# A change to a kernel

A Trainium2 kernel in Tile for eight cores. Each change is traced through the code before it is run; then its result is given, and at the end why.

## The inputs

From the reference program:

~~~python
kernel_name = 'mk_adj_preln_d2_adj_r2_c30c23'
~~~

The reference program's inputs, by name, type and shape, before any split over the cores:

~~~text
x: bfloat16 [8, 1024, 128]
adj: bfloat16 [1024, 1024]
L0_gnn_W: bfloat16 [128, 128]
L0_gnn_b_lin: bfloat16 [128]
L0_gnn_b: bfloat16 [128]
L1_gnn_Wc: bfloat16 [128, 128]
L1_gnn_bc: bfloat16 [128]
L1_gnn_g1: bfloat16 [128]
L1_gnn_be1: bfloat16 [128]
L1_gnn_Wq: bfloat16 [128, 128]
L1_gnn_Wk: bfloat16 [128, 128]
L1_gnn_Wv: bfloat16 [128, 128]
L1_gnn_Wo: bfloat16 [128, 128]
L1_gnn_bo: bfloat16 [128]
L1_gnn_g2: bfloat16 [128]
L1_gnn_be2: bfloat16 [128]
L1_gnn_W1: bfloat16 [128, 256]
L1_gnn_b1: bfloat16 [256]
L1_gnn_W2: bfloat16 [256, 128]
L1_gnn_b2: bfloat16 [128]
L1_gnn_g3: bfloat16 [128]
L1_gnn_be3: bfloat16 [128]
~~~

## The kernel

This version passes the check below.

~~~python
from concourse import bass, mybir
from concourse.masks import make_identity
from concourse.libnrt import ArmIdentity
from concourse.replica_groups import get_dma_mask_from_physical
BF = mybir.dt.bfloat16
F32 = mybir.dt.float32
I32 = mybir.dt.int32
AF = mybir.ActivationFunctionType
ALU = mybir.AluOpType
P = 128
NT = 8
N = 1024
D = 128
H = 4
EPS = 1e-5
L0_SHIFT = 50.0
CHEB_STEPS = 4
RHO = 0.6
WARM = 11
LAG = 4
REP = 32
POOL_MASKS = (8, 13, 18, 23)
CHUNKS = ((0, 4), (4, 2), (6, 2))
def input_shard_spec():
    return {"x": (("core_a", "core_b", "hbm"), None, None)}
def kernel(tc, ins, outs):
    nc = tc.nc
    out = outs[0]
    with (
        tc.tile_pool(name="const", bufs=1) as cp,
        tc.tile_pool(name="work", bufs=2) as wp,
        tc.tile_pool(name="prob", bufs=8) as pp,
        tc.tile_pool(name="small", bufs=4) as sp,
        tc.tile_pool(name="psS", bufs=2, space=bass.MemoryType.PSUM) as psS,
        tc.tile_pool(name="psB", bufs=3, space=bass.MemoryType.PSUM) as psB,
        tc.tile_pool(name="psE", bufs=1, space=bass.MemoryType.PSUM) as psE,
    ):
        def S_ps(dt=F32):
            return psS.tile([P, 1024], dt, name="ps_s", tag="s")
        def S_1(shape, dt=F32):
            return S_ps(dt)[:, 0 : shape[1]]
        def B_ps(shape=(P, 512), dt=F32):
            return psB.tile(list(shape), dt, name="ps_b", tag="b")
        def E_ps(shape=(P, 512), dt=F32):
            return psE.tile(list(shape), dt, name="ps_e", tag="e")
        def const(name, shape, dt=BF):
            return cp.tile(list(shape), dt, name=name)
        x_sb = const("x_sb", [P, NT, D])
        for c, (t0, nb) in enumerate(CHUNKS):
            eng = nc.scalar if c == 0 else nc.sync
            eng.dma_start(out=x_sb[:, t0 : t0 + nb], in_=ins["x"][0, t0 * P : (t0 + nb) * P].rearrange("(p t) d -> p t d", t=nb))
        nc.scalar.preload_act_table_set("natural_log_exp_and_others")
        ident = const("ident", [P, P])
        make_identity(nc, ident[:])
        ones = const("ones", [P, P])
        nc.vector.memset(ones[:], 1.0)
        wide = const("wide", [P, 512])
        nc.vector.memset(wide[:], 0.0)
        ps = E_ps()
        for _ in range(WARM):
            nc.tensor.matmul(ps[:], lhsT=ones[:], rhs=wide[:], start=True, stop=True)
        def keep_warm(ps, n):
            for _ in range(n):
                nc.tensor.matmul(ps[:, 0:512], lhsT=ones[:], rhs=wide[:], start=True, stop=True)
        W0 = const("W0", [P, D])
        nc.sync.dma_start(out=W0[:], in_=ins["L0_gnn_W"][:, :])
        def col(name, key):
            n = ins[key].shape[0] // P
            raw = const(name + "_raw", [P, n])
            nc.sync.dma_start(out=raw[:], in_=ins[key][:].rearrange("(t p) -> p t", p=P))
            t = const(name, [P, n], F32)
            nc.gpsimd.tensor_copy(out=t[:], in_=raw[:])
            return t
        def row(name, key):
            t = const(name, [P, D])
            nc.sync.dma_start(out=t[:], in_=ins[key][:].partition_broadcast(P))
            return t
        A = const("A", [P, NT, N])
        for t in range(NT):
            nc.sync.dma_start(out=A[:, t], in_=ins["adj"][t * P : (t + 1) * P, :])
            if t == 0:
                blin_c = col("blin_c", "L0_gnn_b_lin")
        blin_r = row("blin_r", "L0_gnn_b_lin")
        b_r = row("b_r", "L0_gnn_b")
        wts = {}
        for k in ("Wc", "Wq", "Wk", "Wv", "Wo"):
            wts[k] = const(k, [P, D])
            nc.sync.dma_start(out=wts[k][:], in_=ins["L1_gnn_" + k][:, :])
        bc_r = row("bc_r", "L1_gnn_bc")
        g1c = col("g1c", "L1_gnn_g1")
        be1c = col("be1c", "L1_gnn_be1")
        bo_c = col("bo_c", "L1_gnn_bo")
        g2c = col("g2c", "L1_gnn_g2")
        be2c = col("be2c", "L1_gnn_be2")
        W1 = const("W1", [P, 256])
        nc.sync.dma_start(out=W1[:], in_=ins["L1_gnn_W1"][:, :])
        W2 = const("W2", [P, 2, D])
        nc.sync.dma_start(out=W2[:], in_=ins["L1_gnn_W2"][:, :].rearrange("(t p) d -> p t d", p=P))
        b1c = col("b1c", "L1_gnn_b1")
        b2_r = row("b2_r", "L1_gnn_b2")
        g3_r = row("g3_r", "L1_gnn_g3")
        be3_r = row("be3_r", "L1_gnn_be3")
        onesf = const("onesf", [P, P], F32)
        nc.vector.memset(onesf[:], 1.0)
        mhalf = const("mhalf", [P, NT], F32)
        nc.vector.memset(mhalf[:], -0.5)
        sh_t = const("sh_t", [P, 1], F32)
        nc.vector.memset(sh_t[:], -L0_SHIFT)
        eps_t = const("eps_t", [P, 1], F32)
        nc.vector.memset(eps_t[:], EPS)
        def rsqrt_newton(r, var, nt):
            def t(name, dt=F32):
                return sp.tile([P, nt], dt, name=name, tag=f"{name}{nt}")
            ve = t("ve")
            nc.vector.tensor_scalar(out=ve[:], in0=var, scalar1=EPS, scalar2=None, op0=ALU.add)
            half = t("half", I32)
            nc.vector.tensor_scalar(out=half[:], in0=ve[:].bitcast(I32), scalar1=1, scalar2=None, op0=ALU.arith_shift_right)
            guess = t("guess", I32)
            nc.vector.tensor_scalar(out=guess[:], in0=half[:], scalar1=-1.0, scalar2=float(0x5F3759DF), op0=ALU.mult, op1=ALU.add)
            cur = guess[:].bitcast(F32)
            for k in range(3):
                sq = t("sq")
                nc.vector.tensor_tensor(out=sq[:], in0=cur, in1=cur, op=ALU.mult)
                w = t("w")
                nc.vector.scalar_tensor_tensor(out=w[:], in0=sq[:], scalar=-0.5, in1=ve[:], op0=ALU.mult, op1=ALU.mult)
                nxt = r if k == 2 else t("nxt")
                nc.vector.scalar_tensor_tensor(out=nxt[:], in0=w[:], scalar=1.5, in1=cur, op0=ALU.add, op1=ALU.mult)
                cur = nxt[:]
        def ln(dst, src, nt, rstd="act", sides=None):
            st = sp.tile([P, nt, 6], F32, name="st", tag=f"st{nt}")
            mv = sp.tile([P, nt, 2], F32, name="mv", tag=f"mv{nt}")
            for t in range(nt):
                nc.vector.bn_stats(out=st[:, t], in_=src(t))
            for t in range(nt):
                nc.vector.bn_aggr(out=mv[:, t], in_=st[:, t])
            r = sp.tile([P, nt], F32, name="r", tag=f"r{nt}")
            if rstd == "act":
                lv = sp.tile([P, nt], F32, name="lv", tag=f"lv{nt}")
                nc.scalar.activation(out=lv[:], in_=mv[:, :, 1], func=AF.Ln, bias=eps_t[:])
                nc.scalar.activation(out=r[:], in_=lv[:], func=AF.Exp, scale=-0.5)
            elif rstd == "newton":
                rsqrt_newton(r, mv[:, :, 1], nt)
            else:
                ve = sp.tile([P, nt], F32, name="ve", tag=f"ve{nt}")
                nc.vector.tensor_scalar(out=ve[:], in0=mv[:, :, 1], scalar1=EPS, scalar2=None, op0=ALU.add)
                nc.gpsimd.tensor_tensor(out=r[:], in0=ve[:], in1=mhalf[:, 0:nt], op=ALU.pow)
            sides = sides or (nc.vector,) * nt
            if nc.scalar in sides:
                nmr = sp.tile([P, nt], F32, name="nmr", tag=f"nmr{nt}")
                nc.vector.scalar_tensor_tensor(out=nmr[:], in0=mv[:, :, 0], scalar=-1.0, in1=r[:], op0=ALU.mult, op1=ALU.mult)
            for t in range(nt):
                if sides[t] is nc.scalar:
                    nc.scalar.activation(out=dst(t), in_=src(t), func=AF.Identity, scale=r[:, t : t + 1], bias=nmr[:, t : t + 1])
                else:
                    sides[t].tensor_scalar(out=dst(t), in0=src(t), scalar1=mv[:, t, 0:1], scalar2=r[:, t : t + 1],
                                           op0=ALU.subtract, op1=ALU.mult)
        def transposes(src, nt):
            ps = S_ps(BF)
            for t in range(nt):
                nc.tensor.transpose(ps[:, t * P : (t + 1) * P], src(t), ident[:])
            return ps[:, 0 : nt * P]
        def relu_to_cols(dst, ps, t0, nb, eng):
            o = dst[:, t0 * P : (t0 + nb) * P].rearrange("d (p t) -> d t p", t=nb)
            i = ps.rearrange("d (t p) -> d t p", t=nb)
            if eng is nc.scalar:
                nc.scalar.activation(out=o, in_=i, func=AF.Relu)
            else:
                nc.vector.tensor_scalar(out=o, in0=i, scalar1=0.0, scalar2=None, op0=ALU.max)
        sched = tc.manual_schedule(engines={mybir.EngineType.PE})
        sched.__enter__()
        xz = const("xz", [P, NT, D])
        xrT = const("xrT", [P, N])
        hT = [const(f"hT{k}", [P, 512]) for k in range(2)]
        V0 = const("V0", [P, NT, 129])
        nc.gpsimd.memset(V0[:, :, 128:129], 1.0)
        AT = const("AT", [P, NT, N])
        S = const("S", [P, NT, N])
        e = const("e", [P, NT])
        E = const("E", [P, NT, P])
        En = const("En", [P, NT, P])
        cs = const("cs", [P, 2], F32)
        mu4 = const("four_mu", [P, 1], F32)
        xb = const("xb", [P, NT, D], F32)
        y = const("y", [P, NT, D], F32)
        def transpose_A(t):
            ps = B_ps((P, N), BF)
            for j in range(NT):
                nc.tensor.transpose(ps[:, j * P : (j + 1) * P], A[:, t, j * P : (j + 1) * P], ident[:])
            src = ps[:].rearrange("p (j i) -> p j i", j=NT)
            dst = AT[:, :, t * P : (t + 1) * P]
            if t in (1, 4):
                nc.scalar.activation(out=dst, in_=src, func=AF.Copy)
            else:
                nc.vector.tensor_copy(out=dst, in_=src)
        def column_sums(t):
            for j in range(NT):
                nc.tensor.matmul(dps[:, 1, j], lhsT=A[:, t, j * P : (j + 1) * P], rhs=ones[:, 0:REP],
                                 start=(t == 0 and j == 0), stop=(t == NT - 1), skip_group_check=True)
        def row_sums(t):
            for j in range(NT):
                nc.tensor.matmul(dps[:, 0, t], lhsT=AT[:, j, t * P : (t + 1) * P], rhs=ones[:, 0:REP],
                                 start=False, stop=(j == NT - 1), skip_group_check=True)
        pes = []
        def l0_scores(m):
            ps = S_ps()
            for hf in range(2):
                nc.tensor.matmul(ps[:, hf * 512 : hf * 512 + 512], lhsT=hT[m // 4][:, (m % 4) * P : (m % 4 + 1) * P],
                                 rhs=hT[hf][:], start=True, stop=True)
            pe = pp.tile([P, N], BF, name="pe", tag="pe")
            nc.scalar.activation(out=pe[:], in_=ps[:], func=AF.Exp, bias=sh_t[:])
            pes.append(pe)
        def colsum(V, w):
            ps = B_ps((P, w))
            for t in range(NT):
                nc.tensor.matmul(ps[:], lhsT=ones[:], rhs=V(t), start=(t == 0), stop=(t == NT - 1))
            return ps
        for t0 in (0, 4):
            ln(lambda t: xz[:, t0 + t], lambda t: x_sb[:, t0 + t], 4,
               sides=(nc.vector, nc.vector, nc.gpsimd, nc.scalar) if t0 == 0 else (nc.vector, nc.gpsimd, nc.vector, nc.scalar))
        dps = E_ps((P, 2, NT, REP))
        def take_A(t):
            transpose_A(t)
            column_sums(t)
        take_A(0)
        take_A(1)
        for k, (t0, nb) in enumerate(CHUNKS):
            relu_to_cols(xrT, transposes(lambda t: xz[:, t0 + t], nb), t0, nb, nc.scalar if k == 1 else nc.vector)
            if k == 0:
                take_A(2)
        take_A(3)
        ps = S_ps()
        for hf in range(2):
            nc.tensor.matmul(ps[:, hf * 512 : hf * 512 + 512], lhsT=W0[:], rhs=xrT[:, hf * 512 : hf * 512 + 512], start=True, stop=True)
        nc.scalar.activation(out=hT[0][:], in_=ps[:, 0:512], func=AF.Identity, bias=blin_c[:])
        nc.vector.tensor_scalar(out=hT[1][:], in0=ps[:, 512:], scalar1=blin_c[:], scalar2=None, op0=ALU.add)
        take_A(4)
        take_A(5)
        l0_scores(0)
        take_A(6)
        l0_scores(1)
        take_A(7)
        l0_scores(2)
        for hf in range(2):
            ps = B_ps()
            for t in range(4):
                nc.tensor.matmul(ps[:, t * P : (t + 1) * P], lhsT=xrT[:, (hf * 4 + t) * P : (hf * 4 + t + 1) * P], rhs=W0[:], start=True, stop=True)
            src = ps[:].rearrange("p (t d) -> p t d", t=4)
            if hf == 0:
                nc.vector.tensor_copy(out=V0[:, 0:4, 0:128], in_=src)
            else:
                nc.scalar.activation(out=V0[:, 4:8, 0:128], in_=src, func=AF.Copy)
        l0_scores(3)
        for t in range(NT):
            row_sums(t)
        vs0 = const("vs0", [P, 129])
        ps = colsum(lambda t: V0[:, t], 129)
        nc.scalar.activation(out=vs0[:], in_=ps[:], func=AF.Copy)
        bb = const("bb", [P, D], F32)
        nc.gpsimd.tensor_tensor(out=bb[:], in0=blin_r[:], in1=b_r[:], op=ALU.add)
        nc.gpsimd.tensor_tensor(out=xb[:], in0=x_sb[:], in1=bb[:].unsqueeze(1).broadcast_to([P, NT, D]), op=ALU.add)
        def matvec(v, M):
            ps = E_ps((P, NT, REP))
            for j in range(NT):
                for i in range(NT):
                    nc.tensor.matmul(ps[:, i], lhsT=M[:, j, i * P : (i + 1) * P], rhs=v[:, j : j + 1].broadcast_to([P, REP]),
                                     start=(j == 0 and i == 0), stop=(j == NT - 1), skip_group_check=True)
                if j == 3:
                    yield
            return ps[:, :, 0]
        def eig():
            with tc.high_priority():
                dsb = sp.tile([P, 2, NT], F32, name="dsb", tag="dsb")
                nc.vector.tensor_copy(out=dsb[:], in_=dps[:, :, :, 0])
                ub = sp.tile([P, NT], BF, name="ub", tag="ub")
                nc.vector.tensor_tensor(out=ub[:], in0=dsb[:, 0], in1=dsb[:, 1], op=ALU.add)
                nc.vector.tensor_scalar(out=e[:], in0=dsb[:, 0], scalar1=0.0, scalar2=None, op0=ALU.is_equal)
            yield
            with tc.high_priority():
                tot = E_ps((P, NT))
                nc.tensor.matmul(tot[:], lhsT=ones[:], rhs=ub[:], start=True, stop=True)
                tr = sp.tile([P, 1], F32, name="tr", tag="tr")
                nc.vector.tensor_reduce(out=tr[:], in_=tot[:], axis=mybir.AxisListType.X, op=ALU.add)
                nc.vector.tensor_scalar(out=tr[:], in0=tr[:], scalar1=RHO / N, scalar2=1e-6, op0=ALU.mult, op1=ALU.max)
                nc.vector.reciprocal(out=cs[:, 0:1], in_=tr[:])
                nc.vector.tensor_scalar(out=cs[:, 1:2], in0=cs[:, 0:1], scalar1=2.0, scalar2=None, op0=ALU.mult)
                v_prev = ones[:, 0:NT]
                v_cur = sp.tile([P, NT], BF, name="vk", tag="vk")
                nc.vector.tensor_scalar(out=v_cur[:], in0=ub[:], scalar1=cs[:, 0:1], scalar2=None, op0=ALU.mult)
            yield
            for k in range(CHEB_STEPS):
                with tc.high_priority():
                    u = yield from matvec(v_cur, S)
                    if k < CHEB_STEPS - 1:
                        v_new = sp.tile([P, NT], BF, name="vk", tag="vk")
                        nc.vector.scalar_tensor_tensor(out=v_new[:], in0=u, scalar=cs[:, 1:2], in1=v_prev, op0=ALU.mult, op1=ALU.subtract)
                        v_prev, v_cur = v_cur[:], v_new
                yield
            with tc.high_priority():
                pr = sp.tile([P, 3, NT], F32, name="pr", tag="pr")
                us = sp.tile([P, NT], F32, name="us", tag="us")
                nc.vector.tensor_copy(out=us[:], in_=u)
                nc.vector.tensor_tensor(out=pr[:, 0], in0=v_cur[:], in1=v_cur[:], op=ALU.mult)
                nc.vector.tensor_tensor(out=pr[:, 1], in0=us[:], in1=v_cur[:], op=ALU.mult)
                nc.vector.tensor_tensor(out=pr[:, 2], in0=us[:], in1=us[:], op=ALU.mult)
                dots = E_ps((P, 3 * NT))
                nc.tensor.matmul(dots[:], lhsT=onesf[:], rhs=pr[:].rearrange("p a b -> p (a b)"), start=True, stop=True)
                dd = const("dd", [P, 3], F32)
                nc.vector.tensor_reduce(out=dd[:], in_=dots[:].rearrange("p (a b) -> p a b", a=3), axis=mybir.AxisListType.X, op=ALU.add)
                mu = const("mu", [P, 2], F32)
                nc.vector.reciprocal(out=mu[:, 0:1], in_=dd[:, 0:1])
                nc.vector.tensor_scalar(out=mu[:, 0:1], in0=mu[:, 0:1], scalar1=dd[:, 1:2], scalar2=2e-8, op0=ALU.mult, op1=ALU.add)
                nc.vector.reciprocal(out=mu[:, 1:2], in_=mu[:, 0:1])
                nc.vector.tensor_scalar(out=mu4[:], in0=mu[:, 1:2], scalar1=4.0, scalar2=None, op0=ALU.mult)
        eg = eig()
        step = lambda: next(eg, None)
        step()
        l0_scores(4)
        step()
        l0_scores(5)
        def nat(t):
            t0, nb = next((a, b) for a, b in CHUNKS if a <= t < a + b)
            return bass.ds(t0 * P + t - t0, P, step=nb)
        av = [B_ps((P, 3 * 129)) for _ in range(3)]
        def av_slice(i):
            return av[i // 3][:, (i % 3) * 129 : (i % 3) * 129 + 129]
        def l0_mask(m):
            pm = pp.tile([P, N], BF, name="pm", tag="pm", bufs=4)
            nc.vector.tensor_tensor(out=pm[:], in0=pes[m][:], in1=AT[:, m], op=ALU.mult)
            return pm
        def l0_av(m, pm):
            for i in range(NT):
                nc.tensor.matmul(av_slice(i), lhsT=pm[:, nat(i)], rhs=V0[:, m],
                                 start=(m == 0 and i % 3 == 0), stop=False, skip_group_check=True)
        def add_S(t, eng):
            eng.tensor_tensor(out=S[:, t], in0=A[:, t], in1=AT[:, t], op=ALU.add)
        add_S(6, nc.gpsimd)
        add_S(7, nc.gpsimd)
        nc.gpsimd.tensor_tensor(out=E[:], in0=ident[:].unsqueeze(1).broadcast_to([P, NT, P]),
                                in1=e[:].unsqueeze(2).broadcast_to([P, NT, P]), op=ALU.mult)
        for t0, nb in CHUNKS:
            nc.gpsimd.tensor_copy(out=En[:, t0 : t0 + nb].rearrange("q t p -> q (t p)").rearrange("q (t p) -> q t p", t=nb),
                                  in_=E[:, t0 : t0 + nb].rearrange("q t p -> q (t p)").rearrange("q (p t) -> q t p", t=nb))
        add_S(0, nc.vector)
        add_S(1, nc.vector)
        pms = [l0_mask(0)]
        add_S(2, nc.vector)
        add_S(3, nc.vector)
        pms.append(l0_mask(1))
        add_S(4, nc.vector)
        add_S(5, nc.vector)
        l0_scores(6)
        l0_scores(7)
        for m in range(NT):
            l0_av(m, pms[m])
            if m + 2 < NT:
                pms.append(l0_mask(m + 2))
            if m in (3, 4):
                step()
        for i in range(NT):
            nc.tensor.matmul(av_slice(i), lhsT=En[:, i], rhs=vs0[:], start=False, stop=True, skip_group_check=True)
        step()
        rs = const("rs", [P, NT], F32)
        yz = const("yz", [P, NT, D])
        hxT = const("hxT", [P, N])
        G = const("G", [P, NT, D])
        Gb = const("Gb", [P, NT, D])
        for k in range(3):
            n = min(3, NT - 3 * k)
            nc.vector.reciprocal(out=rs[:, 3 * k : 3 * k + n],
                                 in_=av[k][:, 0 : n * 129].rearrange("p (t d) -> p t d", d=129)[:, :, 128])
        def y_ln(t0):
            for i in range(t0, t0 + 4):
                nc.vector.scalar_tensor_tensor(out=y[:, i], in0=av_slice(i)[:, 0:128], scalar=rs[:, i : i + 1], in1=xb[:, i],
                                               op0=ALU.mult, op1=ALU.add)
            ln(lambda t: yz[:, t0 + t], lambda t: y[:, t0 + t], 4, sides=(nc.scalar, nc.vector, nc.vector, nc.scalar))
        def y_cols(c):
            t0, nb = CHUNKS[c]
            if c == 0:
                ps = transposes(lambda t: yz[:, t0 + t], nb)
            else:
                ps = B_ps((P, nb * P), BF)
                for t in range(nb):
                    nc.tensor.transpose(ps[:, t * P : (t + 1) * P], yz[:, t0 + t], ident[:])
                ps = ps[:]
            relu_to_cols(hxT, ps, t0, nb, nc.scalar if c != 2 else nc.vector)
        def g_half(hf):
            h4 = slice(hf * 4, hf * 4 + 4)
            ps = S_ps()
            for t in range(4):
                nc.tensor.matmul(ps[:, t * P : (t + 1) * P], lhsT=hxT[:, (hf * 4 + t) * P : (hf * 4 + t + 1) * P], rhs=wts["Wc"][:], start=True, stop=True)
            src = ps[:, 0:512].rearrange("p (t d) -> p t d", t=4)
            if hf == 0:
                nc.scalar.activation(out=G[:, h4], in_=src, func=AF.Copy)
            else:
                nc.vector.tensor_copy(out=G[:, h4], in_=src)
            nc.gpsimd.tensor_tensor(out=Gb[:, h4], in0=G[:, h4], in1=bc_r[:].unsqueeze(1).broadcast_to([P, 4, D]), op=ALU.subtract)
        y_ln(0)
        step()
        step()
        step()
        y_ln(4)
        y_cols(0)
        step()
        g_half(0)
        warm = S_ps()
        keep_warm(warm, 4)
        y_cols(1)
        y_cols(2)
        step()
        keep_warm(warm, 2)
        g_half(1)
        keep_warm(warm, 2)
        for _ in eg:
            pass
        x1T = [const(f"x1T{k}", [P, 512]) for k in range(2)]
        x1b = [const(f"x1b{k}", [P, 512]) for k in range(2)]
        qT = [const(f"qT{k}", [P, 512]) for k in range(2)]
        kT = [const(f"kT{k}", [P, 512]) for k in range(2)]
        V = [const(f"V{k}", [P, 4, H, 33]) for k in range(2)]
        for k in range(2):
            nc.gpsimd.memset(V[k][:, :, :, 32:33], 1.0)
        vsum = const("vsum", [P, H * 33])
        vs_ps = []
        def x1_pre(hf):
            U = B_ps()
            for i in range(4):
                for t in range(NT):
                    nc.tensor.matmul(U[:, i * P : (i + 1) * P], lhsT=AT[:, t, (hf * 4 + i) * P : (hf * 4 + i + 1) * P], rhs=G[:, t],
                                     start=(t == 0), stop=(t == NT - 1))
            h = wp.tile([P, 4, D], F32, name="h", tag="h")
            nc.vector.scalar_tensor_tensor(out=h[:].rearrange("p t d -> p (t d)"), in0=U[:], scalar=mu4[:],
                                           in1=Gb[:, hf * 4 : hf * 4 + 4].rearrange("p t d -> p (t d)"), op0=ALU.mult, op1=ALU.subtract)
            z = wp.tile([P, 4, D], BF, name="z", tag="z")
            ln(lambda t: z[:, t], lambda t: h[:, t], 4, sides=(nc.vector, nc.scalar, nc.vector, nc.scalar) if hf == 0 else (nc.vector, nc.vector, nc.vector, nc.gpsimd))
            return z
        def x1_t(hf, z):
            sl = slice(hf * 512, hf * 512 + 512)
            zt = E_ps((P, 512), BF)
            for t in range(4):
                nc.tensor.transpose(zt[:, t * P : (t + 1) * P], z[:, t], ident[:])
            hr = wp.tile([P, 512], BF, name="hr", tag="hr")
            nc.scalar.activation(out=hr[:], in_=zt[:], func=AF.Relu, scale=g1c[:], bias=be1c[:])
            nc.vector.tensor_tensor(out=x1T[hf][:], in0=hr[:], in1=hxT[:, sl], op=ALU.add)
            nc.gpsimd.tensor_scalar(out=x1b[hf][:], in0=x1T[hf][:], scalar1=bo_c[:], scalar2=None, op0=ALU.add)
        def x1_qk(hf):
            ps = B_ps()
            nc.tensor.matmul(ps[:], lhsT=wts["Wk"][:], rhs=x1T[hf][:], start=True, stop=True)
            nc.scalar.activation(out=kT[hf][:], in_=ps[:], func=AF.Copy)
            ps = E_ps()
            nc.tensor.matmul(ps[:], lhsT=wts["Wq"][:], rhs=x1T[hf][:], start=True, stop=True)
            nc.vector.tensor_copy(out=qT[hf][:], in_=ps[:])
        def x1_v(hf):
            ps = B_ps()
            for t in range(4):
                nc.tensor.matmul(ps[:, t * P : (t + 1) * P], lhsT=x1T[hf][:, t * P : (t + 1) * P], rhs=wts["Wv"][:], start=True, stop=True)
            nc.vector.tensor_copy(out=V[hf][:, :, :, 0:32], in_=ps[:].rearrange("p (t h d) -> p t h d", t=4, h=H))
        scale = 1.0 / (32.0 ** 0.5)
        yb = const("yb", [P, NT, D], F32)
        every = [const(f"every{c}", [P, 8, nb * D]) for c, (_, nb) in enumerate(CHUNKS)]
        fin = [const(f"fin{c}", [P, nb * D]) for c, (_, nb) in enumerate(CHUNKS)]
        accs = {}
        groups = [(c, m0, g) for c, (t0, nb) in enumerate(CHUNKS) for m0 in range(0, NT, 4 // nb) for g in range(2)]
        def cols(tiles, t0, nb):
            return tiles[t0 // 4][:, (t0 % 4) * P : (t0 % 4 + nb) * P]
        def scores(i):
            c, m0, g = groups[i]
            t0, nb = CHUNKS[c]
            w, mg = nb * P, 4 // nb
            ps = S_ps()
            for k in range(mg):
                m = m0 + k
                for h in (2 * g, 2 * g + 1):
                    o = (h % 2) * 512 + k * w
                    nc.tensor.matmul(ps[:, o : o + w], lhsT=kT[m // 4][32 * h : 32 * h + 32, (m % 4) * P : (m % 4 + 1) * P],
                                     rhs=cols(qT, t0, nb)[32 * h : 32 * h + 32], start=True, stop=True)
            pe = pp.tile([P, 1024], BF, name="pe", tag="pe")
            nc.scalar.activation(out=pe[:], in_=ps[:], func=AF.Exp, scale=scale)
            pm = pp.tile([P, 2, mg, w], BF, name="pm1", tag="pm1", bufs=7)
            eng = nc.gpsimd if i in POOL_MASKS else nc.vector
            with tc.high_priority():
                eng.tensor_tensor(out=pm[:], in0=pe[:].rearrange("p (h k n) -> p h k n", h=2, k=mg),
                                  in1=AT[:, m0 : m0 + mg, t0 * P : t0 * P + w].unsqueeze(1).broadcast_to([P, 2, mg, w]), op=ALU.mult)
            return pm
        def weigh(i, pm):
            c, m0, g = groups[i]
            t0, nb = CHUNKS[c]
            mg = 4 // nb
            if m0 == 0 and g == 0:
                accs[c] = [B_ps((P, 2, H, 33)) for _ in range(nb // 2)]
            acc = accs[c]
            for k in range(mg):
                for h in (2 * g, 2 * g + 1):
                    for b in range(nb):
                        nc.tensor.matmul(acc[b // 2][:, b % 2, h], lhsT=pm[:, h % 2, k, b * P : (b + 1) * P], rhs=V[(m0 + k) // 4][:, (m0 + k) % 4, h],
                                         start=(m0 + k + g + h == 0 and b % 2 == 0), stop=False, skip_group_check=True)
            if m0 + mg == NT and g == 1:
                for b in range(nb):
                    nc.tensor.matmul(acc[b // 2][:, b % 2].rearrange("p h d -> p (h d)"), lhsT=E[:, t0 + b], rhs=vsum[:],
                                     start=False, stop=True, skip_group_check=True)
        x2T = [const(f"x2T{c}", [P, nb * P]) for c, (_, nb) in enumerate(CHUNKS)]
        def ffn_in(c):
            t0, nb = CHUNKS[c]
            w = nb * P
            acc = accs[c]
            on = wp.tile([P, nb, H, 32], BF, name="on", tag=f"on{nb}")
            for k, a in enumerate(acc):
                rec = sp.tile([P, 2, H], F32, name="rec", tag="rec")
                nc.vector.reciprocal(out=rec[:], in_=a[:, :, :, 32])
                nc.vector.tensor_tensor(out=on[:, 2 * k : 2 * k + 2], in0=a[:, :, :, 0:32],
                                        in1=rec[:].unsqueeze(3).broadcast_to([P, 2, H, 32]), op=ALU.mult)
            yield 1 if c == 1 else 2
            alloc = B_ps if c == 2 else E_ps
            ot = alloc((P, w), BF)
            for t in range(nb):
                nc.tensor.transpose(ot[:, t * P : (t + 1) * P], on[:, t].rearrange("p h d -> p (h d)"), ident[:])
            onT = wp.tile([P, w], BF, name="onT", tag=f"onT{nb}")
            nc.vector.tensor_copy(out=onT[:], in_=ot[:])
            yield 1 if c == 1 else 2
            ps = alloc((P, w))
            for t in range(nb):
                nc.tensor.matmul(ps[:, t * P : (t + 1) * P], lhsT=cols(x1b, t0 + t, 1), rhs=ident[:], start=(t == 0), stop=False,
                                 skip_group_check=True)
            for t in range(nb):
                nc.tensor.matmul(ps[:, t * P : (t + 1) * P], lhsT=onT[:, t * P : (t + 1) * P], rhs=wts["Wo"][:], start=False, stop=True,
                                 skip_group_check=True)
            z = wp.tile([P, nb, D], BF, name="z2", tag=f"z2{nb}")
            if c < 2:
                ln(lambda t: z[:, t], lambda t: ps[:, t * P : (t + 1) * P], nb, "act" if c == 0 else "pool")
            else:
                st = sp.tile([P, nb, 6], F32, name="st", tag=f"st{nb}")
                mv = sp.tile([P, nb, 2], F32, name="mv", tag=f"mv{nb}")
                for t in range(nb):
                    nc.vector.bn_stats(out=st[:, t], in_=ps[:, t * P : (t + 1) * P])
                for t in range(nb):
                    nc.vector.bn_aggr(out=mv[:, t], in_=st[:, t])
                ve = sp.tile([P, nb], F32, name="ve", tag=f"ve{nb}")
                nc.vector.tensor_scalar(out=ve[:], in0=mv[:, :, 1], scalar1=EPS, scalar2=None, op0=ALU.add)
                r = sp.tile([P, nb], F32, name="r", tag=f"r{nb}")
                nc.gpsimd.tensor_tensor(out=r[:], in0=ve[:], in1=mhalf[:, 0:nb], op=ALU.pow)
                yield 1
                for t in range(nb):
                    nc.vector.tensor_scalar(out=z[:, t], in0=ps[:, t * P : (t + 1) * P], scalar1=mv[:, t, 0:1], scalar2=r[:, t : t + 1],
                                            op0=ALU.subtract, op1=ALU.mult)
            yield 3 if c == 1 else 4
            zt = alloc((P, w), BF)
            for t in range(nb):
                nc.tensor.transpose(zt[:, t * P : (t + 1) * P], z[:, t], ident[:])
            nc.vector.tensor_scalar(out=x2T[c][:], in0=zt[:], scalar1=g2c[:], scalar2=be2c[:], op0=ALU.mult, op1=ALU.add)
        gls = [const(f"gl{c}", [P, 2, nb * P]) for c, (_, nb) in enumerate(CHUNKS)]
        up = {}
        down = {}
        st3, r3, nm3, z3s = {}, {}, {}, {}
        def up_mm(c):
            w = CHUNKS[c][1] * P
            up[c] = ps = S_ps()
            for j in range(2):
                nc.tensor.matmul(ps[:, j * 512 : j * 512 + w], lhsT=W1[:, j * P : (j + 1) * P], rhs=x2T[c][:], start=True, stop=True)
        def gelu(c):
            w = CHUNKS[c][1] * P
            for j in range(2):
                nc.scalar.activation(out=gls[c][:, j], in_=up[c][:, j * 512 : j * 512 + w], func=AF.Gelu, bias=b1c[:, j : j + 1])
        def down_pre(c, alloc):
            nb = CHUNKS[c][1]
            down[c] = ps = alloc((P, nb * P))
            nc.tensor.matmul(ps[:], lhsT=ident[:], rhs=b2_r[:].unsqueeze(1).broadcast_to([P, nb, D]), start=True, stop=False)
            for t in range(nb):
                nc.tensor.matmul(ps[:, t * P : (t + 1) * P], lhsT=x2T[c][:, bass.ds(t, P, step=nb)], rhs=ident[:], start=False, stop=False)
        def down_mm(c):
            nb = CHUNKS[c][1]
            for j in range(2):
                for t in range(nb):
                    nc.tensor.matmul(down[c][:, t * P : (t + 1) * P], lhsT=gls[c][:, j, bass.ds(t, P, step=nb)], rhs=W2[:, j],
                                     start=False, stop=(t == nb - 1 and j == 1))
        def ln3_stats(c):
            nb = CHUNKS[c][1]
            st = sp.tile([P, nb, 6], F32, name="st", tag=f"st{nb}")
            mv = sp.tile([P, nb, 2], F32, name="mv", tag=f"mv3{c}", bufs=1)
            for t in range(nb):
                nc.vector.bn_stats(out=st[:, t], in_=down[c][:, t * P : (t + 1) * P])
            for t in range(nb):
                nc.vector.bn_aggr(out=mv[:, t], in_=st[:, t])
            st3[c] = mv
        def ln3_rstd(c):
            nb = CHUNKS[c][1]
            r3[c] = r = sp.tile([P, nb], F32, name="r", tag=f"r3{c}", bufs=1)
            if c == 2:
                rsqrt_newton(r, st3[c][:, :, 1], nb)
            else:
                ve = sp.tile([P, nb], F32, name="ve", tag=f"ve{nb}")
                nc.vector.tensor_scalar(out=ve[:], in0=st3[c][:, :, 1], scalar1=EPS, scalar2=None, op0=ALU.add)
                nc.gpsimd.tensor_tensor(out=r[:], in0=ve[:], in1=mhalf[:, 0:nb], op=ALU.pow)
        def ln3_shift(c):
            nb = CHUNKS[c][1]
            nm3[c] = sp.tile([P, nb], F32, name="nmr", tag=f"nmr3{c}", bufs=1)
            nc.vector.scalar_tensor_tensor(out=nm3[c][:], in0=st3[c][:, :, 0], scalar=-1.0, in1=r3[c][:], op0=ALU.mult, op1=ALU.mult)
        def ln3_apply(c):
            nb = CHUNKS[c][1]
            z3s[c] = z3 = wp.tile([P, nb, D], BF, name="z3", tag=f"z3{c}", bufs=1)
            for t in range(nb):
                src = down[c][:, t * P : (t + 1) * P]
                if c == 2:
                    nc.vector.tensor_scalar(out=z3[:, t], in0=src, scalar1=st3[c][:, t, 0:1], scalar2=r3[c][:, t : t + 1],
                                            op0=ALU.subtract, op1=ALU.mult)
                else:
                    nc.scalar.activation(out=z3[:, t], in_=src, func=AF.Identity, scale=r3[c][:, t : t + 1], bias=nm3[c][:, t : t + 1])
        def finish(c):
            t0, nb = CHUNKS[c]
            zg = wp.tile([P, nb, D], BF, name="zg", tag=f"zg{nb}")
            nc.vector.tensor_tensor(out=zg[:], in0=z3s[c][:], in1=g3_r[:].unsqueeze(1).broadcast_to([P, nb, D]), op=ALU.mult)
            nc.vector.tensor_tensor(out=fin[c][:].rearrange("p (t d) -> p t d", t=nb), in0=zg[:], in1=yb[:, t0 : t0 + nb], op=ALU.add)
        z0 = x1_pre(0)
        z1 = x1_pre(1)
        x1_t(0, z0)
        x1_qk(0)
        pms = {}
        queue = []
        wait = 0
        def advance():
            nonlocal wait
            wait -= 1
            if queue and wait <= 0:
                try:
                    wait = next(queue[0])
                except StopIteration:
                    queue.pop(0)
                    wait = 1
        nc.gpsimd.tensor_tensor(out=yb[:], in0=y[:], in1=be3_r[:].unsqueeze(1).broadcast_to([P, NT, D]), op=ALU.add)
        n = len(groups)
        for i in range(n + LAG):
            if i < n:
                if i == 2:
                    x1_t(1, z1)
                    x1_v(0)
                if i == 5:
                    x1_qk(1)
                if i == 6:
                    x1_v(1)
                if i == 8:
                    ps = E_ps((P, H * 33))
                    for t in range(NT):
                        nc.tensor.matmul(ps[:], lhsT=ones[:], rhs=V[t // 4][:, t % 4].rearrange("p h d -> p (h d)"), start=(t == 0), stop=(t == NT - 1))
                    nc.vector.tensor_copy(out=vsum[:], in_=ps[:])
                pms[i] = scores(i)
            if i >= LAG:
                k = i - LAG
                weigh(k, pms.pop(k))
                c, m0, g = groups[k]
                if k + 1 == n or groups[k + 1][0] != c:
                    if c < 2:
                        queue.append(ffn_in(c))
            advance()
        while queue:
            advance()
        last = ffn_in(2)
        sched.__exit__(None, None, None)
        sched = tc.manual_schedule(engines={mybir.EngineType.PE, mybir.EngineType.Activation, mybir.EngineType.DVE, mybir.EngineType.Pool})
        sched.__enter__()
        up_mm(0)
        gelu(0)
        next(last)
        down_pre(0, E_ps)
        next(last)
        up_mm(1)
        gelu(1)
        next(last)
        down_mm(0)
        down_pre(1, S_1)
        down_mm(1)
        ln3_stats(0)
        ln3_rstd(0)
        next(last)
        for _ in last:
            pass
        up_mm(2)
        gelu(2)
        ln3_stats(1)
        ln3_rstd(1)
        ln3_shift(0)
        ln3_apply(0)
        down_pre(2, B_ps)
        down_mm(2)
        ln3_shift(1)
        ln3_apply(1)
        ln3_stats(2)
        finish(0)
        ln3_rstd(2)
        finish(1)
        ln3_apply(2)
        finish(2)
        sched.__exit__(None, None, None)
        phys = {ArmIdentity(k, n=128).logical: k for k in range(128)}
        with tc.collective(replica_groups=[list(range(8))], shared_outs=[t[:] for t in every], sems=3) as cc:
            for arm in tc.SwitchCoreId([mybir.EngineType.Pool, mybir.EngineType.SP], n=128):
                rank = arm.logical % 8
                dst = ArmIdentity(phys[arm.logical - rank], n=128)
                peers = [phys[arm.logical - rank + k] for k in range(8)]
                landed = sum(get_dma_mask_from_physical(k, dst.pa.phys).bit_count() for k in peers)
                for c, (t0, nb) in enumerate(CHUNKS):
                    cc.remote_dma(every[c][:, rank], fin[c][:], remote_sem=cc.sems[c], pid=dst.pa.pnc, routing_id=dst.pa.rid,
                                  dma_engine_mask=get_dma_mask_from_physical(arm.pa.phys, dst.pa.phys))
                if rank == 0:
                    for c, (t0, nb) in enumerate(CHUNKS):
                        cc.wait_inc(cc.sems[c], landed, acquire=[every[c][:]])
                        nc.sync.dma_start(out=out[:, t0 * P : (t0 + nb) * P].rearrange("r (p t) d -> p r (t d)", t=nb),
                                          in_=every[c][:])
~~~

## The check

Each version is built for the chip and then run in the instruction-level simulator with its race detector on. The run must end, and the outputs must be finite and agree with the reference within bounds. A version can fail by a data race, a semaphore race, a deadlock, NaN or inf, wrong values, a read of memory that it has not written, or a refusal by the build. The simulator fills memory that was never written with NaN and refuses most reads of bytes that still belong to an earlier tile. Tile gives a tile its slot at its first write; tiles of one tag take their slots in the order in which the code first writes them, while other ready work may be reordered; a deadlock over slots is found when the kernel is built.

## Change 1, to the kernel above

~~~diff
--- before.py
+++ after.py
@@ -19,7 +19,7 @@
 WARM = 11
 LAG = 4
 REP = 32
-POOL_MASKS = (8, 13, 18, 23)
+POOL_MASKS = (16, 18, 21, 23, 26)
 CHUNKS = ((0, 4), (4, 2), (6, 2))
 def input_shard_spec():
     return {"x": (("core_a", "core_b", "hbm"), None, None)}
@@ -508,14 +508,14 @@
                 nc.vector.reciprocal(out=rec[:], in_=a[:, :, :, 32])
                 nc.vector.tensor_tensor(out=on[:, 2 * k : 2 * k + 2], in0=a[:, :, :, 0:32],
                                         in1=rec[:].unsqueeze(3).broadcast_to([P, 2, H, 32]), op=ALU.mult)
-            yield 1 if c == 1 else 2
-            alloc = B_ps if c == 2 else E_ps
+            yield 2
+            alloc = B_ps if c else E_ps
             ot = alloc((P, w), BF)
             for t in range(nb):
                 nc.tensor.transpose(ot[:, t * P : (t + 1) * P], on[:, t].rearrange("p h d -> p (h d)"), ident[:])
             onT = wp.tile([P, w], BF, name="onT", tag=f"onT{nb}")
             nc.vector.tensor_copy(out=onT[:], in_=ot[:])
-            yield 1 if c == 1 else 2
+            yield 2
             ps = alloc((P, w))
             for t in range(nb):
                 nc.tensor.matmul(ps[:, t * P : (t + 1) * P], lhsT=cols(x1b, t0 + t, 1), rhs=ident[:], start=(t == 0), stop=False,
@@ -541,8 +541,8 @@
                 for t in range(nb):
                     nc.vector.tensor_scalar(out=z[:, t], in0=ps[:, t * P : (t + 1) * P], scalar1=mv[:, t, 0:1], scalar2=r[:, t : t + 1],
                                             op0=ALU.subtract, op1=ALU.mult)
-            yield 3 if c == 1 else 4
-            zt = alloc((P, w), BF)
+            yield 6 if c == 0 else 99
+            zt = (B_ps if c == 2 else E_ps)((P, w), BF)
             for t in range(nb):
                 nc.tensor.transpose(zt[:, t * P : (t + 1) * P], z[:, t], ident[:])
             nc.vector.tensor_scalar(out=x2T[c][:], in0=zt[:], scalar1=g2c[:], scalar2=be2c[:], op0=ALU.mult, op1=ALU.add)
@@ -614,16 +614,13 @@
         x1_qk(0)
         pms = {}
         queue = []
-        wait = 0
         def advance():
-            nonlocal wait
-            wait -= 1
-            if queue and wait <= 0:
-                try:
-                    wait = next(queue[0])
-                except StopIteration:
-                    queue.pop(0)
-                    wait = 1
+            for item in list(queue):
+                item[1] -= 1
+                if item[1] <= 0:
+                    item[1] = next(item[0], None)
+                    if item[1] is None:
+                        queue.remove(item)
         nc.gpsimd.tensor_tensor(out=yb[:], in0=y[:], in1=be3_r[:].unsqueeze(1).broadcast_to([P, NT, D]), op=ALU.add)
         n = len(groups)
         for i in range(n + LAG):
@@ -647,45 +644,45 @@
                 c, m0, g = groups[k]
                 if k + 1 == n or groups[k + 1][0] != c:
                     if c < 2:
-                        queue.append(ffn_in(c))
+                        queue.append([ffn_in(c), 1])
             advance()
-        while queue:
-            advance()
+        (tail1, _), = queue
         last = ffn_in(2)
         sched.__exit__(None, None, None)
         sched = tc.manual_schedule(engines={mybir.EngineType.PE, mybir.EngineType.Activation, mybir.EngineType.DVE, mybir.EngineType.Pool})
         sched.__enter__()
+        next(last)
         up_mm(0)
         gelu(0)
+        for _ in tail1:
+            pass
         next(last)
         down_pre(0, E_ps)
-        next(last)
         up_mm(1)
-        gelu(1)
         next(last)
         down_mm(0)
-        down_pre(1, S_1)
-        down_mm(1)
+        gelu(1)
         ln3_stats(0)
         ln3_rstd(0)
-        next(last)
         for _ in last:
             pass
+        down_pre(1, S_1)
         up_mm(2)
+        down_mm(1)
         gelu(2)
+        ln3_shift(0)
+        ln3_apply(0)
         ln3_stats(1)
         ln3_rstd(1)
-        ln3_shift(0)
-        ln3_apply(0)
         down_pre(2, B_ps)
         down_mm(2)
         ln3_shift(1)
         ln3_apply(1)
+        finish(0)
         ln3_stats(2)
-        finish(0)
         ln3_rstd(2)
+        ln3_apply(2)
         finish(1)
-        ln3_apply(2)
         finish(2)
         sched.__exit__(None, None, None)
         phys = {ArmIdentity(k, n=128).logical: k for k in range(128)}
@@ -694,12 +691,17 @@
                 rank = arm.logical % 8
                 dst = ArmIdentity(phys[arm.logical - rank], n=128)
                 peers = [phys[arm.logical - rank + k] for k in range(8)]
-                landed = sum(get_dma_mask_from_physical(k, dst.pa.phys).bit_count() for k in peers)
+                landed = sum(get_dma_mask_from_physical(k, dst.pa.phys).bit_count() for k in peers[1:])
+                if rank == 0:
+                    cc.wait_entry_barrier(synchronizes=[])
                 for c, (t0, nb) in enumerate(CHUNKS):
+                    if rank == 0:
+                        nc.sync.dma_start(out=out[0, t0 * P : (t0 + nb) * P].rearrange("(p t) d -> p (t d)", t=nb), in_=fin[c][:])
+                        continue
                     cc.remote_dma(every[c][:, rank], fin[c][:], remote_sem=cc.sems[c], pid=dst.pa.pnc, routing_id=dst.pa.rid,
                                   dma_engine_mask=get_dma_mask_from_physical(arm.pa.phys, dst.pa.phys))
                 if rank == 0:
                     for c, (t0, nb) in enumerate(CHUNKS):
                         cc.wait_inc(cc.sems[c], landed, acquire=[every[c][:]])
-                        nc.sync.dma_start(out=out[:, t0 * P : (t0 + nb) * P].rearrange("r (p t) d -> p r (t d)", t=nb),
-                                          in_=every[c][:])
+                        nc.sync.dma_start(out=out[1:8, t0 * P : (t0 + nb) * P].rearrange("r (p t) d -> p r (t d)", t=nb),
+                                          in_=every[c][:, 1:8])
~~~

### Trace

**Step 1. The hunks.**
- `POOL_MASKS`: five mask products go to GpSimd (groups 16, 18, 21, 23, 26); tags `pe` and `pm1`.
- `ffn_in`, first part: yields become 2; chunk 1 takes `ot` and `ps` from `psB` (tag b, three slots) instead of `psE` (tag e, one slot).
- `ffn_in`, last part: `yield 6 if c == 0 else 99`; `zt` is B for chunk 2, otherwise E.
- `advance`: every queue entry has its own counter.
- Tail: `tail1` is unpacked from the queue, and up, gelu, down, stats, apply and finish are reordered under a schedule fixed for PE, ACT, DVE and Pool.
- Collective: rank 0 copies its own `fin[c]` to `out[0]`; `landed` covers `peers[1:]`; the final store covers rows 1 to 7.

**Step 2. Mask products.** Chunk 0 has 8 × 2 = 16 groups (0 to 15), chunk 1 has groups 16 to 23, chunk 2 has 24 to 31, so n = 32. Groups 16, 18, 21, 23 and 26 all have `mg` = 2 and w = 256. Their inputs are `pe` and `AT`, both in SBUF, and the output `pm` is SBUF, so the rule that GpSimd cannot touch PSUM is kept. When `scores(i)` writes a mask, the live ones are i-4 to i, which is five against `bufs=7`. `pe` has eight slots, and each is released by its product. A slower Pool product delays `weigh`, but the product depends on nothing issued later on PE.

**Step 3. The queue by hand.** `ffn_in(0)` is appended at k = 15, i = 19, with counter 1.
- i = 19: counter 0, `on` for chunk 0, new counter 2.
- i = 21: `ot` in E, `onT`, counter 2.
- i = 23: `ps` in E, layer norm, counter 6.
- i = 29: `zt` in E, `x2T[0]`; the generator ends, `next(item[0], None)` gives None, and the entry is removed. The loop walks `list(queue)`, so the removal skips nobody.

`ffn_in(1)` is appended at k = 23, i = 27.
- i = 27: `on`, counter 2.
- i = 29: `ot` in B, counter 2.
- i = 31: `ps` in B, `ln(..., "pool")` writes `z`, counter 99.
- i = 35, the last trip: counter 95.

One entry therefore remains, a two-element list, and `(tail1, _), = queue` unpacks it. `tail1` stands just before its `zt`.

**Step 4. Can tag b run out of slots in section one?** `accs[0]` takes two slots at i = 4; `x1_qk(1)` and `x1_v(1)` pass through the third at i = 5 and 6. `accs[1]` takes that third slot at i = 20. `on` at i = 19 reads both `accs[0]` tiles for the last time. `accs[2]` is first written at i = 28 and takes one of them; `ot` of chunk 1 at i = 29 takes the other. `ps` at i = 31 needs a third slot, which is that of `accs[1]`, last read by `on` at i = 27. Every release comes from a DVE instruction whose PE inputs are earlier in PE order, so no cycle forms.

**Step 5. Tag e with two generators interleaved.** At i = 27 to 29 both generators are active, but chunk 1 uses only B until the tail. E carries `ot` (21), `ps` (23) and `zt` (29), each read by DVE or by layer norm before the next is written. The `vsum` tile at i = 8 is earlier. The single E slot suffices.

**Step 6. Accumulation bits.** The Trainium skill's PSUM page says that `first_mm` clears the written bits of the whole bank in the quadrants written. Chunk 1's `ps` now has a B bank to itself: `start=(t == 0)` clears it, the t = 1 matmul finds clear bits and overwrites, and the `Wo` matmuls add. `accs[2]`, still open in another bank, is not affected. In the tail, `down_pre(1, S_1)` opens a group at columns 0 to 255 of one S tile, and `up_mm(2)` starts groups in the other S tile before `down_mm(1)` closes the first. An S tile is 1024 fp32, two whole banks, so the bits stay separate.

**Step 7. Generator positions in the tail.** For chunk 2 the yields are: after `on`, after `onT`, after the `pow`, and after `z` (99). The three `next(last)` calls reach the first three; `for _ in last` writes `z`, then `zt`, then `x2T[2]`. `for _ in tail1` writes `x2T[1]` before `up_mm(1)` and `down_pre(1, ...)`. `x2T[0]` was written at i = 29, before `up_mm(0)`. No operand is used early.

**Step 8. Slots under the fixed orders.**
- S: `up[0]`, then `up[1]`, then `down[1]` in the slot freed by `gelu(0)`, then `up[2]` in the slot freed by `gelu(1)`. ACT order is gelu 0, 1, 2, apply 0, apply 1, so both releases come before anything that needs `up_mm(2)`.
- E: `zt` of chunk 1 is freed by the DVE write of `x2T[1]`, then `down[0]` stays until `ln3_apply(0)`. Nothing else takes E.
- B: `ot`, `ps`, `zt` of chunk 2 and `down[2]`. `accs[2]` is freed by the first `next(last)`, and `ps` by the `z` writes in DVE order.

**Step 9. Cross-engine cycles in the tail.** DVE runs on2, x2T1, onT2, stats of chunk 2, stats 0, z2, x2T2, shift 0, stats 1, shift 1, finish 0, stats 2, Newton, apply 2, finish 1, finish 2. Stats 0 need `down_mm(0)`, which needs `gelu(0)`; both precede the `zt` transposes on PE. Shift 0 needs Pool's second `pow`, which follows chunk 2's `pow`. Stats 1 need `down_mm(1)`, behind `up_mm(2)`, behind `x2T[2]`, which DVE has already issued. `finish(1)` needs ACT's apply 1, which waits on shift 1, before it in DVE order. Every edge goes forward.

**Step 10. Small tiles.** `z22`, `on2` and `onT2` have two slots, one for each of chunks 1 and 2. `st2` and `ve2` rotate over four slots with readers directly behind them. `mv3`, `r3` and `nmr3` have their own tags per chunk.

**Step 11. Is the wait count still exact?** Rank 0 reaches `continue` and never calls `remote_dma`, so seven senders remain, and `peers[1:]` names exactly them. Each sender's mask uses the same source and destination pair as the sum. Counting `peers` would have hung; this count does not.

**Step 12. Rank 0's local row.** `out[0, ...]` as `(p t) d -> p (t d)` is [128, nb·128], the shape of `fin[c]`. It reads SBUF written by `finish(c)` under the same name, and Tile tracks that dependency. `out[1:8]` against `every[c][:, 1:8]` gives [128, 7, nb·128] on both sides. `every[c][:, 0]` is never written, and the store no longer reads it. The two stores to `out` hit disjoint rows.

**Step 13. Entry barrier.** Rank 0 issues no remote write that could carry an entry wait, and the added `cc.wait_entry_barrier(synchronizes=[])` stands before its stores and waits. The method's body is not printed, and the Trainium skill does not say what it does; this is the residual doubt, pointing at a build check or a semaphore race.

**Step 14. Weighing.** No slot cycle, missing writer or wrong count was found. The riskiest new access is rank 0's final read of `every[c][:, 1:8]`, closed by `cc.wait_inc(cc.sems[c], landed, acquire=[every[c][:]])` with `landed` over the seven actual senders. The forecast is that the version passes.

Verdict before the run: it passes the check (chance of passing: 84 in 100).

### Result

The version passed the check.

## Why change 1 passed

A near version deadlocked:

~~~text
concourse.bass_interp.DeadlockException: Deadlock detected!
Tile ps_e_1916 (needed by I-1917, InstMatmult from kernel.py::547) is waiting for a slot of tag 'e' of pool 'psE' (bufs=1); all of that tag's slots are held by ps_e_1865.
If the tiles on a line above must be live at the same time, raise bufs= for their tag or give some of them another tag.
Core 0, ins I-1918, InstMatmult from kernel.py::547 deadlocked waiting for instruction I-1917, InstMatmult from kernel.py::547 to start in instruction I-1918
Core 0, ins I-1919, InstTensorScalarPtr from kernel.py::548 deadlocked waiting for instruction I-1918, InstMatmult from kernel.py::547 to complete in instruction I-1919
[cut]
~~~

From that version to this one:

~~~diff
--- before.py
+++ after.py
@@ -543,5 +543,5 @@
                                             op0=ALU.subtract, op1=ALU.mult)
             yield 6 if c == 0 else 99
-            zt = E_ps((P, w), BF)
+            zt = (B_ps if c == 2 else E_ps)((P, w), BF)
             for t in range(nb):
                 nc.tensor.transpose(zt[:, t * P : (t + 1) * P], z[:, t], ident[:])
@@ -693,4 +693,6 @@
                 peers = [phys[arm.logical - rank + k] for k in range(8)]
                 landed = sum(get_dma_mask_from_physical(k, dst.pa.phys).bit_count() for k in peers[1:])
+                if rank == 0:
+                    cc.wait_entry_barrier(synchronizes=[])
                 for c, (t0, nb) in enumerate(CHUNKS):
                     if rank == 0:
~~~

The fragile place is the single slot of tag `e` in the tail. `down_pre(0, E_ps)` puts `down[0]` there, and only the readers of `down[0]` release it, the last being `ln3_apply(0)` on ACT. That apply waits for `ln3_shift(0)` on DVE, and in ACT order it also stands behind `gelu(2)`. Under the manual schedule both come after chunk 2's `zt`: `gelu(2)` needs `up_mm(2)`, which needs `x2T[2]`, which the `zt` transposes feed, and DVE writes `x2T[2]` before `ln3_shift(0)`.

A `zt` of chunk 2 in E would therefore wait for a slot whose release waits for `zt`. The near version has this: `zt = E_ps((P, w), BF)`. Its message says `ps_e_1916` waits for tag `e` while `ps_e_1865` holds it, with `InstTensorScalarPtr` stuck behind the transposes. The repair moves only chunk 2's `zt` out of E, so that is the waiting tile; the E tile written just before it in code order is `down[0]`, which holds the one slot.

This version writes `zt = (B_ps if c == 2 else E_ps)((P, w), BF)`, so chunk 2 takes one of three B slots and the tail's only E tile before `down[0]`, chunk 1's `zt`, is freed by the `x2T[1]` write. The rule, from the message and the code: a tile waits until its tag's slot is released, and with fixed engine orders that release must not depend on the waiting tile. In the starting kernel `alloc` gave chunk 2 B for `zt` too.

On a chip. No chip run of this version is shown, and a pass in the simulator leaves that open.

The trace in hindsight. The forecast was right. Step 8 decided it: `down[0]` holds E until `ln3_apply(0)`, and "Nothing else takes E", since chunk 2's `zt` is in B. It did not spell out the cycle that an E `zt` would form.

Step 4 is false in "Every release comes from a DVE instruction": the B tile of `x1_qk(1)` is released by the ACT copy `nc.scalar.activation(out=kT[hf][:], ...)`. That PE input too comes earlier, so the conclusion stands.

The pass settles step 13's doubt about `wait_entry_barrier` for this checker only; that step rested on an unprinted body. Step 11's hang from counting all of `peers` is not run.

To carry over. When a tail under a manual schedule reorders work or moves a tile to a tag with one slot, take the tile that holds the slot, find its last access, read or write, in each fixed engine order, and check that this access does not need the tile now waiting for the slot.
